# A change to a kernel

A Trainium2 kernel in Tile for eight cores. Each change is traced through the code before it is run; then its result is given, and at the end why.

## The inputs

From the reference program:

~~~python
kernel_name = 'mk_xattn_seq_d2_seqx_r2_ea539b'
~~~

The reference program's inputs, by name, type and shape, before any split over the cores:

~~~text
x: bfloat16 [4, 1024, 512]
ctx_768: bfloat16 [4, 1024, 384]
L0_xattn_Wq: bfloat16 [512, 1024]
L0_xattn_Wk: bfloat16 [384, 1024]
L0_xattn_Wv: bfloat16 [384, 1024]
L0_xattn_Wo: bfloat16 [1024, 512]
L0_xattn_bo: bfloat16 [512]
L0_xattn_gamma: bfloat16 [512]
L0_xattn_beta: bfloat16 [512]
L1_xattn_norm_w: bfloat16 [512]
L1_xattn_wq: bfloat16 [512, 512]
L1_xattn_wkv: bfloat16 [384, 1024]
L1_xattn_wout: bfloat16 [512, 512]
~~~

## The kernel

This version passes the check below.

~~~python
import ml_dtypes
import numpy as np
from collections import deque
from contextlib import ExitStack
from concourse import bass, mybir
from concourse.libnrt import PhysicalAddress, logical_to_physical_core_id
from concourse.kernels.custom_comms.operand import get_peer_info
F32 = mybir.dt.float32
BF = mybir.dt.bfloat16
ALU = mybir.AluOpType
ACTF = mybir.ActivationFunctionType
AX = mybir.AxisListType
ET = mybir.EngineType
P = 128
SHIFT = 30.0
RMIN, RMAX = 1e-36, 1e30
GROUPS = [list(range(8))]
def input_shard_spec():
    return {
        "x": (("core_a", "core_b"), "hbm", None),
        "ctx_768": (("core_a", "core_b"), "hbm", None),
    }
def _rope_tables():
    inv_freq = 1.0 / 10000.0 ** (np.arange(0, 32, 2, dtype=np.float32) / 32)
    t = np.arange(1024, dtype=np.float32)
    fr = np.einsum("i,j->ij", t, inv_freq).astype(np.float32)
    c, s = np.cos(fr), np.sin(fr)
    return np.ascontiguousarray(np.concatenate([c, c, -s, s], axis=-1).astype(ml_dtypes.bfloat16))
def _phys(arm, rank):
    base = arm.logical - arm.logical % 8
    phys = logical_to_physical_core_id(base + rank, arm.node_id_4)
    return PhysicalAddress.from_phys(phys, node_id=arm.node_id_4)
def _peer(arm, sender, rank):
    return get_peer_info(sender, _phys(arm, rank))
def kernel(tc, ins, outs):
    nc = tc.nc
    out = outs[0]
    pid = nc.sync.partition_id()
    half = pid % 2
    x_d = ins["x"].rearrange("a t d -> (a t) d")
    ctx_d = ins["ctx_768"].rearrange("a t d -> (a t) d")
    rope = nc.inline_tensor(_rope_tables(), name="rope_tab")
    ident_d = nc.inline_tensor(np.eye(128).astype(ml_dtypes.bfloat16), name="ident_tab")
    with ExitStack() as es:
        sb = es.enter_context(tc.tile_pool(name="sb", bufs=1))
        wk2 = es.enter_context(tc.tile_pool(name="wk2", bufs=2))
        pP = es.enter_context(tc.tile_pool(name="pP", bufs=6))
        psS = es.enter_context(tc.psum_pool(name="psS", bufs=3))
        psA = es.enter_context(tc.psum_pool(name="psA", bufs=1))
        psM = es.enter_context(tc.psum_pool(name="psM", bufs=1))
        mhalf = sb.tile([P, 16], F32, name="mhalf")
        nc.gpsimd.memset(mhalf[:], -0.5)
        ident = sb.tile([P, P], BF, name="ident")
        gb = sb.tile([P, 8], F32, name="gb")
        gam, bet = gb[:, 0:4], gb[:, 4:8]
        nw = sb.tile([P, 4], F32, name="nw")
        bo = sb.tile([P, 512], BF, name="bo")
        x_sb = sb.tile([P, 4, 512], BF, name="x_sb")
        ctx_sb = sb.tile([P, 4, 384], BF, name="ctx_sb")
        wk_sb = sb.tile([P, 3, 1024], BF, name="wk_sb")
        wq_sb = sb.tile([P, 4, 1024], BF, name="wq_sb", tag="wq")
        wv_sb = sb.tile([P, 3, 1024], BF, name="wv_sb")
        wo_sb = sb.tile([P, 8, 512], BF, name="wo_sb")
        w1q_sb = sb.tile([P, 4, 512], BF, name="w1q_sb")
        w1kv_sb = sb.tile([P, 3, 1024], BF, name="w1kv_sb")
        w1o_sb = sb.tile([P, 4, 512], BF, name="w1o_sb")
        rtab = sb.tile([P, 4, 4, 16], BF, name="rtab")
        x_r = x_d[:, :].rearrange("(n p) d -> p n d", p=P)
        ctx_r = ctx_d[:, :].rearrange("(n p) d -> p n d", p=P)
        wk_r = ins["L0_xattn_Wk"].rearrange("(k p) n -> p k n", p=P)
        wq_r = ins["L0_xattn_Wq"].rearrange("(k p) n -> p k n", p=P)
        wv_r = ins["L0_xattn_Wv"].rearrange("(k p) n -> p k n", p=P)
        small = sb.tile([P, 12], BF, name="small")
        nc.sync.dma_start(x_sb[:, 0:2, :], x_r[:, 0:2, :])
        nc.scalar.dma_start(ident[:], ident_d[:, :])
        nc.scalar.dma_start(ctx_sb[:], ctx_r)
        with nc.allow_non_contiguous_dma(reason="small"):
            nc.sync.dma_start(small[:, 0:4], ins["L0_xattn_gamma"].rearrange("(k p) -> p k", p=P))
            nc.sync.dma_start(small[:, 4:8], ins["L0_xattn_beta"].rearrange("(k p) -> p k", p=P))
        nc.sync.dma_start(wk_sb[:, :, 0:256], wk_r[:, :, 0:256])
        nc.scalar.dma_start(wq_sb[:, :, 0:256], wq_r[:, :, 0:256])
        nc.sync.dma_start(wv_sb[:, :, 0:512], wv_r[:, :, 0:512])
        nc.sync.dma_start(wk_sb[:, :, 256:1024], wk_r[:, :, 256:1024])
        nc.sync.dma_start(wq_sb[:, :, 256:1024], wq_r[:, :, 256:1024])
        nc.sync.dma_start(x_sb[:, 2:4, :], x_r[:, 2:4, :])
        nc.sync.dma_start(wv_sb[:, :, 512:1024], wv_r[:, :, 512:1024])
        with nc.allow_non_contiguous_dma(reason="small"):
            nc.sync.dma_start(small[:, 8:12], ins["L1_xattn_norm_w"].rearrange("(k p) -> p k", p=P))
        nc.sync.dma_start(bo[:], ins["L0_xattn_bo"].rearrange("(o n) -> o n", o=1).broadcast_to([P, 512]))
        nc.sync.dma_start(rtab[:].rearrange("p n a b -> p n (a b)"),
                          rope[bass.ds(half * 512, 512), :].rearrange("(n p) c -> p n c", p=P))
        nc.sync.dma_start(w1kv_sb[:], ins["L1_xattn_wkv"].rearrange("(k p) n -> p k n", p=P))
        nc.sync.dma_start(wo_sb[:], ins["L0_xattn_Wo"].rearrange("(k p) n -> p k n", p=P))
        nc.sync.dma_start(w1q_sb[:], ins["L1_xattn_wq"].rearrange("(k p) n -> p k n", p=P))
        nc.sync.dma_start(w1o_sb[:], ins["L1_xattn_wout"].rearrange("(k p) n -> p k n", p=P))
        KN, VN = 4 * 512, 4 * 8 * 65
        ctxT = sb.tile([P, 3, 512], BF, name="ctxT")
        hT = sb.tile([P, 4, 512], BF, name="hT", tag="hT")
        KVo = [sb.tile([P, KN + VN], BF, name=f"KVo{g}") for g in range(2)]
        KVr = [sb.tile([P, KN + VN], BF, name=f"KVr{g}") for g in range(2)]
        QT = sb.tile([P, 8, 512], BF, name="QT")
        part = sb.tile([P, 8, 260], F32, name="part", tag="part")
        cur = {}
        def alloc_o():
            cur["O"] = sb.tile([P, 4, 1024], BF, name="O", tag="O")
            cur["OT"] = sb.tile([P, 8, 512], BF, name="OT", tag="OT")
        alloc_o()
        x1 = sb.tile([P, 4, 512], F32, name="x1")
        K1N, V1N = 4 * 512, 4 * 16 * 33
        KV1o = sb.tile([P, K1N + V1N], BF, name="KV1o")
        KV1r = sb.tile([P, K1N + V1N], BF, name="KV1r")
        Q1z = sb.tile([P, 4, 4, 2, 128], BF, name="Q1z")
        q1t = sb.tile([P, 4, 2, 512], BF, name="q1t")
        k1n = sb.tile([P, 4, 512], BF, name="k1n", tag="k1n")
        rec = sb.tile([P, 128], F32, name="rec")
        R0 = rec[:, 0:64].rearrange("p (h q) -> p h q", q=4)
        R1 = rec[:, 64:128].rearrange("p (q h) -> p q h", q=4)
        okm = sb.tile([P, 128], BF, name="okm")
        ok = sb.tile([P, 2], F32, name="ok")
        okb = sb.tile([P, 2], BF, name="okb")
        okall = sb.tile([P, 8, 2], BF, name="okall")
        okc = sb.tile([P, 1], BF, name="okc")
        ones = sb.tile([P, 1], BF, name="ones")
        nc.vector.memset(ones[:], 1.0)
        count = sb.tile([1, 1], mybir.dt.int32, name="count")
        def kt_ap(t, g, p4):
            return t[g][:, p4 * 512:(p4 + 1) * 512]
        def v_ap(t, g):
            return t[g][:, KN:KN + VN].rearrange("p (k h d) -> p k h d", k=4, d=65)
        def v1_ap(t):
            return t[:, K1N:K1N + V1N].rearrange("p (k h d) -> p k h d", k=4, d=33)
        for g in range(2):
            nc.vector.memset(v_ap(KVo, g)[:, :, :, 64:65], 1.0)
        nc.vector.memset(v1_ap(KV1o)[:, :, :, 32:33], 1.0)
        def ring(name, shape, dt):
            return psS.tile(shape, dt, name=name, tag="S")
        def mbank(name, shape, dt):
            return psM.tile(shape, dt, name=name, tag="M")
        def ecopy(eng, dst, src):
            if eng == "a":
                nc.scalar.copy(dst, src)
            else:
                nc.vector.tensor_copy(dst, src)
        st = sb.tile([P, 4, 6], F32, name="st")
        mv = sb.tile([P, 4, 2], F32, name="mv")
        rstd = sb.tile([P, 4], F32, name="rstd")
        xh = sb.tile([P, 4, 512], BF, name="xh", tag="xh")
        def layernorm(b):
            for n in (2 * b, 2 * b + 1):
                nc.vector.bn_stats(st[:, n, :], x_sb[:, n, :])
                nc.vector.bn_aggr(mv[:, n, :], st[:, n, :])
            sl = slice(2 * b, 2 * b + 2)
            nc.vector.tensor_scalar(rstd[:, sl], mv[:, sl, 1], 1e-5, None, ALU.add)
            nc.gpsimd.tensor_tensor(rstd[:, sl], rstd[:, sl], mhalf[:, 0:2], ALU.pow)
            for n in (2 * b, 2 * b + 1):
                nc.vector.tensor_scalar(xh[:, n, :], x_sb[:, n, :], mv[:, n, 0:1], rstd[:, n:n + 1],
                                        ALU.subtract, ALU.mult)
        man = tc.manual_schedule(engines={ET.PE, ET.Activation, ET.DVE, ET.Pool})
        man.__enter__()
        warm = sb.tile([P, 512], BF, name="warm", tag="raw0")
        nc.vector.memset(warm[:], 0.0)
        wps = ring("warm", [P, 512], F32)
        for _ in range(9):
            nc.tensor.matmul(wps[:], lhsT=warm[:, 0:P], rhs=warm[:], start=True, stop=True)
        layernorm(0)
        nc.gpsimd.tensor_copy(gb[:], small[:, 0:8])
        def t_ctx():
            pa = ring("tp", [P, 1024], BF)
            pb = ring("tp", [P, 512], BF)
            for k in range(3):
                for n in range(4):
                    t, c = (pa, k * 4 + n) if k < 2 else (pb, n)
                    nc.tensor.transpose(t[:, c * P:(c + 1) * P], ctx_sb[:, n, k * P:(k + 1) * P], ident[:])
            nc.scalar.copy(ctxT[:, 0:2, :].rearrange("p k c -> p (k c)"), pa[:])
            nc.scalar.copy(ctxT[:, 2, :], pb[:])
        def h_evac(b, k, src, e):
            o = hT[:, k, b * 256:(b + 1) * 256]
            if e == "a":
                nc.scalar.activation(o, src, ACTF.Identity, bias=bet[:, k:k + 1], scale=gam[:, k:k + 1])
            else:
                nc.vector.tensor_scalar(o, src, gam[:, k:k + 1], bet[:, k:k + 1], ALU.mult, ALU.add)
        def t_h0():
            ps = [ring("tp", [P, 512], BF) for _ in range(2)]
            for n in range(2):
                for k in range(4):
                    nc.tensor.transpose(ps[k % 2][:, (k // 2) * 256 + n * P:(k // 2) * 256 + (n + 1) * P],
                                        xh[:, n, k * P:(k + 1) * P], ident[:])
            for k in range(4):
                h_evac(0, k, ps[k % 2][:, (k // 2) * 256:(k // 2 + 1) * 256], "va"[k % 2])
        def t_h1():
            ps = mbank("tp", [P, 1024], BF)
            for k in range(4):
                for n in range(2):
                    nc.tensor.transpose(ps[:, (k * 2 + n) * P:(k * 2 + n + 1) * P],
                                        xh[:, 2 + n, k * P:(k + 1) * P], ident[:])
            for k in range(4):
                h_evac(1, k, ps[:, k * 256:(k + 1) * 256], "v")
            yield 0
        def q_proj(b, p0, np_, e, al=mbank):
            ps = al("qp", [P, np_, 256], F32)
            for i in range(np_):
                p = p0 + i
                for k in range(4):
                    nc.tensor.matmul(ps[:, i, :], lhsT=wq_sb[:, k, p * P:(p + 1) * P],
                                     rhs=hT[:, k, b * 256:(b + 1) * 256], start=(k == 0), stop=(k == 3))
                if i < np_ - 1:
                    yield 1
            ecopy(e, QT[:, p0:p0 + np_, b * 256:(b + 1) * 256], ps[:])
            yield 0
        def k_proj(p0, np_, e, al=mbank):
            ps = al("kp", [P, np_, 512], F32)
            for i in range(np_):
                p = p0 + i
                for k in range(3):
                    nc.tensor.matmul(ps[:, i, :], lhsT=wk_sb[:, k, p * P:(p + 1) * P],
                                     rhs=ctxT[:, k, :], start=(k == 0), stop=(k == 2))
                if i < np_ - 1:
                    yield 1
            o = (p0 % 4) * 512
            ecopy(e, KVo[p0 // 4][:, o:o + 512 * np_], ps[:].rearrange("p a c -> p (a c)"))
            yield 0
        def v_proj(kt0, g, e):
            ps = ring("vp", [P, 2, 512], F32)
            for i in range(2):
                kt = kt0 + i
                for k in range(3):
                    nc.tensor.matmul(ps[:, i, :], lhsT=ctxT[:, k, kt * P:(kt + 1) * P],
                                     rhs=wv_sb[:, k, g * 512:(g + 1) * 512], start=(k == 0), stop=(k == 2))
            ecopy(e, v_ap(KVo, g)[:, kt0:kt0 + 2, :, 0:64], ps[:].rearrange("p a (h d) -> p a h d", d=64))
            yield 0
        def ot_tr(b, g, al=mbank):
            ps = al("otp", [P, 4, 256], BF)
            for i in range(4):
                p = 4 * g + i
                for n in range(2):
                    nc.tensor.transpose(ps[:, i, n * P:(n + 1) * P], cur["O"][:, 2 * b + n, p * P:(p + 1) * P], ident[:])
            nc.vector.tensor_copy(cur["OT"][:, 4 * g:4 * g + 4, b * 256:(b + 1) * 256], ps[:])
            yield 0
        rst = sb.tile([P, 4, 6], F32, name="rst")
        rmv = sb.tile([P, 4, 2], F32, name="rmv")
        rr = sb.tile([P, 4], F32, name="rr")
        xn = sb.tile([P, 4, 512], BF, name="xn", tag="xh")
        xnT = sb.tile([P, 4, 512], BF, name="xnT")
        def wo_proj(q):
            ps = mbank("wo", [P, 512], F32)
            for p in range(8):
                nc.tensor.matmul(ps[:], lhsT=cur["OT"][:, p, q * P:(q + 1) * P], rhs=wo_sb[:, p, :],
                                 start=(p == 0), stop=(p == 7))
                if p % 2 and p < 7:
                    yield 1
            nc.vector.scalar_tensor_tensor(x1[:, q, :], ps[:], 0.125, x1[:, q, :], ALU.mult, ALU.add)
            def post():
                nc.vector.bn_stats(rst[:, q, :], x1[:, q, :])
                nc.vector.bn_aggr(rmv[:, q, :], rst[:, q, :])
                yield 1
                nc.vector.scalar_tensor_tensor(rr[:, q:q + 1], rmv[:, q, 0:1], rmv[:, q, 0:1], rmv[:, q, 1:2],
                                               ALU.mult, ALU.add)
                nc.vector.tensor_scalar(rr[:, q:q + 1], rr[:, q:q + 1], 1e-5, None, ALU.add)
                nc.gpsimd.tensor_tensor(rr[:, q:q + 1], rr[:, q:q + 1], mhalf[:, 0:1], ALU.pow)
                yield 2
                nc.vector.tensor_scalar(xn[:, q, :], x1[:, q, :], rr[:, q:q + 1], None, ALU.mult)
            vq.append([0, post(), ("xn", q)])
            yield 0
        def xn_tr(q, al=mbank):
            ps = al("tp", [P, 512], BF)
            for k in range(4):
                nc.tensor.transpose(ps[:, k * P:(k + 1) * P], xn[:, q, k * P:(k + 1) * P], ident[:])
            nc.vector.tensor_copy(xnT[:, :, q * P:(q + 1) * P], ps[:].rearrange("p (k c) -> p k c", k=4))
            yield 0
        done = set()
        vq = deque()
        def rope_norm(raw, tab, write, qscale):
            t1 = wk2.tile([P, 512], BF, name="t1", tag="t1")
            t2 = wk2.tile([P, 512], BF, name="t2", tag="t2")
            ss = wk2.tile([P, 16], F32, name="ss", tag="ss")
            rnb = wk2.tile([P, 16], BF, name="rnb", tag="rnb")
            r4 = raw[:].rearrange("p (h a d) -> p h a d", a=2, d=16)
            o4 = t2[:].rearrange("p (h a d) -> p h a d", a=2, d=16)
            cosb = tab[:, 0:2, :].rearrange("p a d -> p (a d)").unsqueeze(1).broadcast_to([P, 16, 32])
            nsb = tab[:, 2, :].unsqueeze(1).broadcast_to([P, 16, 16])
            psb = tab[:, 3, :].unsqueeze(1).broadcast_to([P, 16, 16])
            nc.vector.tensor_tensor(t1[:].rearrange("p (h d) -> p h d", d=32),
                                    raw[:].rearrange("p (h d) -> p h d", d=32), cosb, ALU.mult)
            nc.vector.tensor_tensor(o4[:, :, 0, :], r4[:, :, 1, :], nsb, ALU.mult)
            nc.vector.tensor_tensor(o4[:, :, 1, :], r4[:, :, 0, :], psb, ALU.mult)
            yield 1
            nc.vector.tensor_tensor(t1[:], t1[:], t2[:], ALU.add)
            nc.vector.tensor_tensor(t2[:], t1[:], t1[:], ALU.mult)
            yield 1
            nc.vector.tensor_reduce(ss[:], t2[:].rearrange("p (h d) -> p h d", d=32), AX.X, ALU.add)
            nc.vector.tensor_scalar(ss[:], ss[:], 1e-24, qscale, ALU.max, ALU.mult)
            nc.gpsimd.tensor_tensor(rnb[:], ss[:], mhalf[:], ALU.pow)
            yield 4
            write(t1, rnb)
        def k1_proj(kt, e):
            ps = ring("k1p", [P, 512], F32)
            for k in range(3):
                nc.tensor.matmul(ps[:], lhsT=ctxT[:, k, kt * P:(kt + 1) * P], rhs=w1kv_sb[:, k, 0:512],
                                 start=(k == 0), stop=(k == 2))
            def wr(t1, rnb):
                nc.vector.tensor_tensor(k1n[:, kt, :].rearrange("p (h d) -> p h d", d=32),
                                        t1[:].rearrange("p (h d) -> p h d", d=32),
                                        rnb[:].unsqueeze(2).broadcast_to([P, 16, 32]), ALU.mult)
            kv = wk2.tile([P, 512], BF, name="raw", tag="raw")
            ecopy(e, kv[:], ps[:])
            vq.append([0, rope_norm(kv, rtab[:, kt], wr, 1.0), ("k1", kt)])
            yield 0
        def v1_proj(kt, e):
            ps = mbank("v1p", [P, 512], F32)
            for k in range(3):
                nc.tensor.matmul(ps[:], lhsT=ctxT[:, k, kt * P:(kt + 1) * P], rhs=w1kv_sb[:, k, 512:1024],
                                 start=(k == 0), stop=(k == 2))
            ecopy(e, v1_ap(KV1o)[:, kt, :, 0:32], ps[:].rearrange("p (h d) -> p h d", d=32))
            yield 0
        def k1_tr(kt):
            ps = mbank("k1t", [P, 4, P], BF)
            for t in range(4):
                nc.tensor.transpose(ps[:, t, :], k1n[:, kt, t * P:(t + 1) * P], ident[:])
            nc.vector.tensor_copy(KV1o[:, 0:K1N].rearrange("p (t c) -> p t c", t=4)[:, :, kt * P:(kt + 1) * P], ps[:])
            yield 0
        def q1_proj(q):
            ps = mbank("q1p", [P, 512], F32)
            for k in range(4):
                nc.tensor.matmul(ps[:], lhsT=xnT[:, k, q * P:(q + 1) * P], rhs=w1q_sb[:, k, :],
                                 start=(k == 0), stop=(k == 3))
                if k == 1:
                    yield 1
            def wr(t1, rnb):
                for par in range(2):
                    nc.vector.tensor_tensor(
                        q1t[:, q, par, :].rearrange("p (h a d) -> p h a d", a=2, d=32)[:, :, par, :],
                        t1[:].rearrange("p (h a d) -> p h a d", a=2, d=32)[:, :, par, :],
                        rnb[:].rearrange("p (h a) -> p h a", a=2)[:, :, par].unsqueeze(2).broadcast_to([P, 8, 32]),
                        ALU.mult)
            raw = wk2.tile([P, 512], BF, name="raw", tag="raw")
            nc.vector.tensor_copy(raw[:], ps[:])
            vq.append([0, rope_norm(raw, rtab[:, q], wr, 1.0 / 32.0), ("q1", q)])
            yield 0
        def q1_tr(q, al=mbank):
            ps = al("q1tp", [P, 1024], BF)
            for i in range(8):
                t, par = i // 2, i % 2
                nc.tensor.transpose(ps[:, i * P:(i + 1) * P], q1t[:, q, par, t * P:(t + 1) * P], ident[:])
            nc.vector.tensor_copy(Q1z[:, q].rearrange("p t a c -> p (t a c)"), ps[:])
            yield 0
        O1 = sb.tile([P, 4, 512], BF, name="O1", tag="k1n")
        O1T = sb.tile([P, 4, 512], BF, name="O1T")
        yb = sb.tile([P, 4, 512], BF, name="yb")
        evs = {}
        def o1_tr(q, al=mbank):
            ps = al("o1t", [P, 512], BF)
            for k in range(4):
                nc.tensor.transpose(ps[:, k * P:(k + 1) * P], O1[:, q, k * P:(k + 1) * P], ident[:])
            nc.vector.tensor_copy(O1T[:, :, q * P:(q + 1) * P], ps[:].rearrange("p (k c) -> p k c", k=4))
            yield 0
        def w1o_proj(q):
            ps = mbank("w1o", [P, 512], F32)
            for k in range(4):
                nc.tensor.matmul(ps[:], lhsT=O1T[:, k, q * P:(q + 1) * P], rhs=w1o_sb[:, k, :],
                                 start=(k == 0), stop=(k == 3))
                if k == 1:
                    yield 1
            nc.vector.tensor_tensor(yb[:, q, :], ps[:], x1[:, q, :], ALU.add)
            yield 0
        def check(c, i):
            nc.vector.tensor_scalar(okm[:, c], rec[:, c], RMIN, None, ALU.is_ge)
            nc.vector.scalar_tensor_tensor(okm[:, c], rec[:, c], RMAX, okm[:, c], ALU.is_le, ALU.mult)
            nc.vector.tensor_reduce(ok[:, i:i + 1], okm[:, c], AX.X, ALU.min)
        def share_flags():
            nc.vector.tensor_tensor(okb[:], ok[:, 0:1].broadcast_to([P, 2]), ok[:, 1:2].broadcast_to([P, 2]), ALU.min)
            with tc.collective(replica_groups=GROUPS, shared_outs=[okall[:]], sems=1, stream="flags") as cc:
                inc = cc.remote_dma_broadcast_einops(okall[:], okb[:], remote_sem=cc.sems[0], repeat="R p f -> S p R f")
                cc.wait_inc(cc.sems[0], inc, acquire=[okall[:]])
        def count_flags():
            nc.vector.tensor_reduce(okc[:], okall[:].rearrange("p r f -> p (r f)"), AX.X, ALU.min)
            ps = psA.tile([1, 1], F32, name="cnt", tag="acc")
            nc.tensor.matmul(ps[:], lhsT=okc[:], rhs=ones[:], start=True, stop=True)
            nc.vector.tensor_copy(count[:], ps[:])
        last = {}
        def last_part(u, tr):
            for k in (2 * u, 2 * u + 1):
                nc.tensor.transpose(tr[:, (k % 2) * P:(k % 2 + 1) * P], O1[:, 3, k * P:(k + 1) * P], ident[:])
            nc.vector.tensor_copy(O1T[:, 2 * u:2 * u + 2, 384:512], tr[:].rearrange("p (k c) -> p k c", k=2))
        def last_mm(u, c):
            for k in (2 * u, 2 * u + 1):
                nc.tensor.matmul(last["ps"][:, c], lhsT=O1T[:, k, 384:512], rhs=w1o_sb[:, k, c],
                                 start=(u == 0 and k == 0 and c.start == 0), stop=(k == 3), skip_group_check=True)
        halves = slice(0, 256), slice(256, 512)
        def last_head():
            last_part(0, ring("o1t", [P, 256], BF))
            last["ps"] = mbank("w1o", [P, 512], F32)
            last_mm(0, slice(0, 512))
        def last_tail():
            last_part(1, ring("o1t", [P, 256], BF))
            check(slice(112, 128), 1)
            share_flags()
            for c in halves:
                last_mm(1, c)
                nc.vector.tensor_tensor(yb[:, 3, c], last["ps"][:, c], x1[:, 3, c], ALU.add)
            send_out(3, halves)
        o5 = out.rearrange("b (h n p) d -> (b h) n p d", h=2, p=P)
        evs = {}
        def out_buf(q):
            evs[q] = sb.tile([P, 7, 512], BF, name=f"ev{q}", tag=("wq", "part", "OT", "O")[q])
        def send_out(q, parts=(slice(0, 512),), name="out"):
            out_buf(q)
            ev = evs[q]
            with tc.collective(replica_groups=GROUPS, shared_outs=[ev[:, :, c] for c in parts], sems=len(parts),
                               stream=f"{name}{q}") as cc:
                for arm in tc.SwitchCoreId([ET.Pool, ET.SP], n=128):
                    r = arm.logical % 8
                    pr = _peer(arm, arm.pa, 0) if r else None
                    if not r:
                        cc.wait_entry_barrier(synchronizes=[])
                        inc = sum(bin(_peer(arm, _phys(arm, k), 0).peer_dma_mask).count("1") for k in range(1, 8))
                    for c, sem in zip(parts, cc.sems):
                        if r:
                            cc.remote_dma(ev[:, r - 1, c], yb[:, q, c], remote_sem=sem, pid=pr.peer_pid,
                                          routing_id=pr.peer_routing_id, dma_engine_mask=pr.peer_dma_mask)
                        else:
                            nc.sync.dma_start(o5[0, q, :, c], yb[:, q, c])
                            cc.wait_inc(sem, inc, acquire=[ev[:, :, c]])
                            nc.sync.dma_start(o5[1:8, q, :, c].rearrange("r p d -> p r d"), ev[:, :, c])
        def pair_send(pieces, name):
            with tc.collective(replica_groups=GROUPS, shared_outs=[d[:] for d, _ in pieces],
                               sems=len(pieces), stream=name) as cc:
                for arm in tc.SwitchCoreId([ET.Pool], n=128):
                    pr = _peer(arm, arm.pa, (arm.logical % 8) ^ 1)
                    for (d, s), sem in zip(pieces, cc.sems):
                        cc.remote_dma(d[:], s[:], remote_sem=sem, pid=pr.peer_pid, routing_id=pr.peer_routing_id,
                                      dma_engine_mask=pr.peer_dma_mask)
                        cc.wait_inc(sem, bin(pr.peer_dma_mask).count("1"), acquire=[d[:]])
        def send_kv(g):
            pair_send([(KVr[g], KVo[g])], f"kv{g}")
        def send_kv1():
            pair_send([(KV1r, KV1o)], "l1")
        chunks = []
        for p in range(8):
            for kp in range(2):
                chunks.append(("A", 0, p, kp))
        for p in range(8):
            for kp in range(2, 4):
                chunks.append(("B", 0, p, kp))
        for p in range(8):
            for kp in range(4):
                chunks.append(("C", 1, p, kp))
        for q in range(4):
            for tp in range(2):
                for kt in range(8):
                    chunks.append(("D", q, tp, kt))
        n = len(chunks)
        st_S, st_P, acc = {}, {}, {}
        def src0(kt):
            return (KVo, kt) if kt < 4 else (KVr, kt - 4)
        def S(i):
            kind, b, u, kk = chunks[i]
            s = psS.tile([P, 2, 512], F32, name="S", tag="S")
            if kind != "D":
                for j in range(2):
                    T, kt = src0(2 * kk + j)
                    for h in range(2):
                        r = slice(64 * h, 64 * h + 64)
                        nc.tensor.matmul(s[:, h, j * 256:(j + 1) * 256],
                                         lhsT=kt_ap(T, u // 4, u % 4)[r, kt * P:(kt + 1) * P],
                                         rhs=QT[r, u, b * 256:(b + 1) * 256], start=True, stop=True,
                                         skip_group_check=True)
            else:
                T, kt = (KV1o, kk) if kk < 4 else (KV1r, kk - 4)
                for h in range(2):
                    r = slice(64 * h, 64 * h + 64)
                    for tt in range(2):
                        c = (2 * u + tt) * 512 + kt * P
                        nc.tensor.matmul(s[:, h, tt * 256:(tt + 1) * 256], lhsT=T[r, c:c + P],
                                         rhs=Q1z[r, b, 2 * u + tt].rearrange("p a c -> p (a c)"),
                                         start=True, stop=True, skip_group_check=True)
            st_S[i] = s
        def E(i):
            kind = chunks[i][0]
            pt = pP.tile([P, 2, 512], BF, name="Pt", tag="Pt")
            nc.scalar.activation(pt[:], st_S.pop(i)[:], ACTF.Exp, bias=(0.0 if kind == "D" else -SHIFT))
            st_P[i] = pt
        def A(i):
            kind, b, u, kk = chunks[i]
            pt = st_P.pop(i)
            if kind != "D":
                first, last = kk == (2 if kind == "B" else 0), kk == (1 if kind == "A" else 3)
                if first:
                    acc[0] = psA.tile([P, 512], F32, name="acc", tag="acc")
                a = acc[0]
                for j in range(2):
                    T, kt = src0(2 * kk + j)
                    for h in range(2):
                        for q in range(2):
                            o = (h * 2 + q) * 65
                            nc.tensor.matmul(a[:, o:o + 65],
                                             lhsT=pt[:, h, j * 256 + q * P:j * 256 + (q + 1) * P],
                                             rhs=v_ap(T, u // 4)[:, kt, 2 * (u % 4) + h, :],
                                             start=(first and j == 0 and h == 0 and q == 0),
                                             stop=(last and j == 1), skip_group_check=True)
                if last:
                    if kind == "A":
                        nc.vector.tensor_copy(part[:, u, :], a[:, 0:260])
                        return
                    t = a
                    if kind == "B":
                        t = wk2.tile([P, 260], F32, name="tot", tag="tot")
                        nc.vector.tensor_tensor(t[:], a[:, 0:260], part[:, u, :], ALU.add)
                    tv = t[:, 0:260].rearrange("p (h q d) -> p h q d", h=2, d=65)
                    rc = R0[:, 2 * u:2 * u + 2, 2 * b:2 * b + 2]
                    nc.vector.reciprocal(rc, tv[:, :, :, 64])
                    nc.vector.tensor_tensor(
                        cur["O"][:, 2 * b:2 * b + 2, u * P:(u + 1) * P].rearrange("p q (h d) -> p h q d", h=2),
                        tv[:, :, :, 0:64], rc.unsqueeze(3).broadcast_to([P, 2, 2, 64]), ALU.mult)
            else:
                if kk == 0:
                    acc[0] = psA.tile([P, 512], F32, name="acc", tag="acc")
                a = acc[0]
                T, kt = (KV1o, kk) if kk < 4 else (KV1r, kk - 4)
                for i in range(8):
                    tt, h, par = i // 4, (i // 2) % 2, i % 2
                    c = tt * 256 + par * P
                    nc.tensor.matmul(a[:, i * 33:(i + 1) * 33], lhsT=pt[:, h, c:c + P],
                                     rhs=v1_ap(T)[:, kt, 8 * u + i, :],
                                     start=(kk == 0 and i == 0), stop=(kk == 7), skip_group_check=True)
                if kk == 7:
                    tv = a[:, 0:264].rearrange("p (h d) -> p h d", d=33)
                    rc = R1[:, b, 8 * u:8 * u + 8]
                    nc.vector.reciprocal(rc, tv[:, :, 32])
                    nc.vector.tensor_tensor(
                        O1[:, b, u * 256:(u + 1) * 256].rearrange("p (h d) -> p h d", d=32),
                        tv[:, :, 0:32], rc.unsqueeze(2).broadcast_to([P, 8, 32]), ALU.mult)
        def run(g):
            if g is not None:
                for _ in g:
                    pass
        def x1_init(q):
            nc.gpsimd.tensor_tensor(x1[:, q, :], x_sb[:, q, :], bo[:], ALU.add)
        def w1q_scale(k):
            nc.gpsimd.tensor_scalar(w1q_sb[:, k, :], w1q_sb[:, k, :], nw[:, k:k + 1], 0.0, ALU.mult, ALU.add)
        def q1t_zero():
            nc.gpsimd.tensor_copy(nw[:], small[:, 8:12])
            nc.gpsimd.memset(q1t[:], 0.0)
        slots = {}
        def at(slot, fn, *a, step=0, q=1):
            slots.setdefault(slot, []).append((fn, a, step, q))
        at(0, v_proj, 2, 0, "a", q=0)
        at(0, k_proj, 2, 1, "v")
        at(0, q_proj, 0, 2, 2, "v", ring, q=0)
        at(1, layernorm, 1)
        at(2, k_proj, 3, 1, "v")
        at(3, v_proj, 0, 1, "a", q=0)
        at(3, q1t_zero)
        at(4, k_proj, 4, 1, "v")
        at(4, q_proj, 0, 4, 2, "v", ring, q=0)
        at(4, send_kv, 0)
        at(6, k_proj, 5, 1, "v")
        at(7, v_proj, 2, 1, "a", q=0)
        at(8, k_proj, 6, 1, "v")
        at(8, q_proj, 0, 6, 2, "v", ring, q=0)
        at(10, k_proj, 7, 1, "v")
        at(11, t_h1)
        at(12, k1_proj, 0, "v", q=0)
        at(13, send_kv, 1)
        at(15, v1_proj, 0, "a")
        at(16, k1_proj, 1, "v", q=0)
        at(19, v1_proj, 1, "a")
        at(20, q_proj, 1, 0, 2, "a", ring, q=0)
        at(22, k1_proj, 2, "v", q=0)
        at(24, k1_tr, 0)
        at(25, v1_proj, 2, "a")
        at(26, k1_proj, 3, "v", q=0)
        at(29, ot_tr, 0, 0)
        at(30, q_proj, 1, 2, 2, "a", ring, q=0)
        at(31, k1_tr, 1)
        at(33, ot_tr, 0, 1)
        at(34, wo_proj, 0, step=1)
        at(39, v1_proj, 3, "a")
        at(40, k1_tr, 2)
        at(41, k1_tr, 3)
        at(41, send_kv1)
        at(42, q_proj, 1, 4, 2, "a", ring, q=0)
        at(43, xn_tr, 0)
        at(44, q1_proj, 0, step=1)
        at(48, q_proj, 1, 6, 2, "a", ring, q=0)
        at(49, ot_tr, 1, 0)
        at(50, wo_proj, 1, step=1)
        at(57, q1_tr, 0)
        at(58, xn_tr, 1)
        at(59, q1_proj, 1, step=1)
        at(65, ot_tr, 1, 1, ring, q=0)
        at(66, wo_proj, 2, step=1)
        at(71, wo_proj, 3, step=2)
        at(73, q1_tr, 1, ring, q=0)
        at(77, xn_tr, 2, ring, q=0)
        at(78, q1_proj, 2, step=2)
        at(82, o1_tr, 0, ring, q=0)
        at(82, w1o_proj, 0, step=2)
        at(85, send_out, 0)
        at(85, xn_tr, 3, ring, q=0)
        at(86, q1_proj, 3, step=2)
        at(89, q1_tr, 2, ring, q=0)
        at(98, o1_tr, 1, ring, q=0)
        at(99, q1_tr, 3, ring, q=0)
        at(100, w1o_proj, 1, step=2)
        at(103, send_out, 1)
        at(114, o1_tr, 2, ring, q=0)
        at(116, w1o_proj, 2, step=2)
        at(119, send_out, 2)
        at(121, last_head)
        at(119, check, slice(0, 112), 0)
        for i in range(4):
            at((13, 18, 22, 26)[i], x1_init, i)
            at(29 + 2 * i, w1q_scale, i)
        needs = {k1_tr: "k1", q1_tr: "q1", xn_tr: "xn"}
        queues = deque(), deque()
        def bg(slot):
            for fn, a, step, q in slots.pop(slot, ()):
                queues[q].append([fn, a, step, slot])
            for run_q in queues:
                while run_q and run_q[0][3] <= slot:
                    it = run_q[0]
                    if it[0] in needs and (needs[it[0]], it[1][0]) not in done:
                        break
                    if it[0] is not None:
                        it[1], it[0] = it[0](*it[1]), None
                    while it[1] is not None and next(it[1], 0):
                        if it[2]:
                            it[3] = slot + it[2]
                            break
                    else:
                        run_q.popleft()
            j = slot + 1
            if slot % 2 == 0 and (j < 32 or (j < 64 and j % 4 == 3) or j % 8 == 7):
                return
            for job in vq:
                if job[0] <= slot:
                    w = next(job[1], 0)
                    job[0] = slot + w
                    if not w:
                        vq.remove(job)
                        done.add(job[2])
                    break
        def exact_head(lhsT, ks, vs, d, o):
            s = ring("xs", [P, 1024], F32)
            for i, k in enumerate(ks):
                nc.tensor.matmul(s[:, i * 512:(i + 1) * 512], lhsT=lhsT, rhs=k, start=True, stop=True)
            nmx = wk2.tile([P, 1], F32, name="nmx", tag="nmx")
            den = wk2.tile([P, 1], F32, name="den", tag="den")
            nc.vector.tensor_reduce(nmx[:], s[:], AX.X, ALU.max, negate=True)
            pe = pP.tile([P, 1024], BF, name="pe", tag="Pt")
            nc.scalar.activation(pe[:], s[:], ACTF.Exp, bias=nmx[:], accum_out=den[:])
            nc.vector.reciprocal(den[:], den[:])
            tp = ring("xt", [P, 1024], BF)
            for k in range(8):
                nc.tensor.transpose(tp[:, k * P:(k + 1) * P], pe[:, k * P:(k + 1) * P], ident[:])
            pt = pP.tile([P, 1024], BF, name="pet", tag="Pt")
            nc.vector.tensor_copy(pt[:], tp[:])
            a = psA.tile([P, 64], F32, name="xa", tag="acc")
            for k in range(8):
                nc.tensor.matmul(a[:, 0:d], lhsT=pt[:, k * P:(k + 1) * P], rhs=vs[k], start=(k == 0), stop=(k == 7))
            nc.vector.tensor_scalar(o, a[:, 0:d], den[:], None, ALU.mult)
        def exact():
            def flush():
                while vq:
                    job = vq.popleft()
                    for _ in job[1]:
                        pass
            alloc_o()
            for q in range(4):
                nc.vector.tensor_tensor(x1[:, q, :], x_sb[:, q, :], bo[:], ALU.add)
                for h in range(16):
                    u, r = h // 2, slice(64 * (h % 2), 64 * (h % 2) + 64)
                    exact_head(QT[r, u, q * P:(q + 1) * P], [kt_ap(T, u // 4, u % 4)[r, :] for T in (KVo, KVr)],
                               [v_ap(T, u // 4)[:, k, h % 8, 0:64] for T in (KVo, KVr) for k in range(4)], 64,
                               cur["O"][:, q, h * 64:(h + 1) * 64])
            for b in range(2):
                for g in range(2):
                    run(ot_tr(b, g))
            for q in range(4):
                run(wo_proj(q))
                flush()
                run(xn_tr(q))
                run(q1_proj(q))
                flush()
                run(q1_tr(q))
                for h in range(16):
                    t, r, par = h // 4, slice(64 * ((h // 2) % 2), 64 * ((h // 2) % 2) + 64), h % 2
                    exact_head(Q1z[r, q, t, par, :], [T[r, t * 512:(t + 1) * 512] for T in (KV1o, KV1r)],
                               [v1_ap(T)[:, k, h, 0:32] for T in (KV1o, KV1r) for k in range(4)], 32,
                               O1[:, q, h * 32:(h + 1) * 32])
                run(o1_tr(q))
                run(w1o_proj(q))
            for q in range(4):
                send_out(q, name="exact")
        t_ctx()
        t_h0()
        run(k_proj(0, 1, "a"))
        run(q_proj(0, 0, 1, "v", ring))
        S(0)
        E(0)
        S(1)
        E(1)
        run(k_proj(1, 1, "a"))
        run(q_proj(0, 1, 1, "v", ring))
        run(v_proj(0, 0, "v"))
        nper = n // 2
        for m in range(nper):
            for j in (2 * m + 2, 2 * m + 3):
                if j < n:
                    S(j)
                    E(j)
            bg(2 * m)
            for j in (2 * m, 2 * m + 1):
                A(j)
            bg(2 * m + 1)
        assert not slots and not any(queues) and not vq
        last_tail()
        count_flags()
        with tc.If(nc.values_load(count[0:1, 0:1], min_val=0, max_val=P) < P):
            exact()
        man.__exit__(None, None, None)
~~~

## The check

Each version is built for the chip and then run in the instruction-level simulator with its race detector on. The run must end, and the outputs must be finite and agree with the reference within bounds. A version can fail by a data race, a semaphore race, a deadlock, NaN or inf, wrong values, a read of memory that it has not written, or a refusal by the build. The simulator fills memory that was never written with NaN and refuses most reads of bytes that still belong to an earlier tile. Tile gives a tile its slot at its first write; tiles of one tag take their slots in the order in which the code first writes them, while other ready work may be reordered; a deadlock over slots is found when the kernel is built. The race detector takes semaphore waits and drains, with what follows from them, as order. Queue order serves between TensorE's matmuls and transposes, except in the row-tile case below; on another engine it does not order a compute instruction's write after an earlier compute instruction's read, whatever the distance. It also counts as data races, when nothing orders them, two engines on one PSUM bank and 32-partition quadrant, reads included; two matmuls from different row tiles of one tiling mode into one bank and quadrant; and two Pool instructions in which different Q7 cores both read or both write the same 16 partitions, the cores being counted from each operand's start partition. A wait on an engine's compute instruction covers its earlier compute instructions. Most reads of SBUF or PSUM bytes last written under another tensor's name are refused, padding included.

## Change 1, to the kernel above

~~~diff
--- before.py
+++ after.py
@@ -109,8 +109,8 @@
         K1N, V1N = 4 * 512, 4 * 16 * 33
         KV1o = sb.tile([P, K1N + V1N], BF, name="KV1o")
         KV1r = sb.tile([P, K1N + V1N], BF, name="KV1r")
-        Q1z = sb.tile([P, 4, 4, 2, 128], BF, name="Q1z")
-        q1t = sb.tile([P, 4, 2, 512], BF, name="q1t")
+        Q1T = sb.tile([P, 4, 4, 128], BF, name="Q1T")
+        q1n = sb.tile([P, 4, 512], BF, name="q1n")
         k1n = sb.tile([P, 4, 512], BF, name="k1n", tag="k1n")
         rec = sb.tile([P, 128], F32, name="rec")
         R0 = rec[:, 0:64].rearrange("p (h q) -> p h q", q=4)
@@ -326,22 +326,18 @@
                 if k == 1:
                     yield 1
             def wr(t1, rnb):
-                for par in range(2):
-                    nc.vector.tensor_tensor(
-                        q1t[:, q, par, :].rearrange("p (h a d) -> p h a d", a=2, d=32)[:, :, par, :],
-                        t1[:].rearrange("p (h a d) -> p h a d", a=2, d=32)[:, :, par, :],
-                        rnb[:].rearrange("p (h a) -> p h a", a=2)[:, :, par].unsqueeze(2).broadcast_to([P, 8, 32]),
-                        ALU.mult)
+                nc.vector.tensor_tensor(q1n[:, q, :].rearrange("p (h d) -> p h d", d=32),
+                                        t1[:].rearrange("p (h d) -> p h d", d=32),
+                                        rnb[:].unsqueeze(2).broadcast_to([P, 16, 32]), ALU.mult)
             raw = wk2.tile([P, 512], BF, name="raw", tag="raw")
             nc.vector.tensor_copy(raw[:], ps[:])
             vq.append([0, rope_norm(raw, rtab[:, q], wr, 1.0 / 32.0), ("q1", q)])
             yield 0
         def q1_tr(q, al=mbank):
-            ps = al("q1tp", [P, 1024], BF)
-            for i in range(8):
-                t, par = i // 2, i % 2
-                nc.tensor.transpose(ps[:, i * P:(i + 1) * P], q1t[:, q, par, t * P:(t + 1) * P], ident[:])
-            nc.vector.tensor_copy(Q1z[:, q].rearrange("p t a c -> p (t a c)"), ps[:])
+            ps = al("q1tp", [P, 4, 128], BF)
+            for t in range(4):
+                nc.tensor.transpose(ps[:, t, :], q1n[:, q, t * P:(t + 1) * P], ident[:])
+            nc.vector.tensor_copy(Q1T[:, q], ps[:])
             yield 0
         O1 = sb.tile([P, 4, 512], BF, name="O1", tag="k1n")
         O1T = sb.tile([P, 4, 512], BF, name="O1T")
@@ -435,45 +431,49 @@
         def send_kv1():
             pair_send([(KV1r, KV1o)], "l1")
         chunks = []
+        def unit(kind, b, u, ks):
+            chunks.extend((kind, b, u, k) for k in ks)
         for p in range(8):
-            for kp in range(2):
-                chunks.append(("A", 0, p, kp))
+            unit("A", 0, p, range(2))
         for p in range(8):
-            for kp in range(2, 4):
-                chunks.append(("B", 0, p, kp))
-        for p in range(8):
-            for kp in range(4):
-                chunks.append(("C", 1, p, kp))
-        for q in range(4):
-            for tp in range(2):
-                for kt in range(8):
-                    chunks.append(("D", q, tp, kt))
+            unit("B", 0, p, range(2, 4))
+        for c in "C0 C1 C2 C3 C4 C5 D00 C6 C7 D01 D10 D11 D20 D21 D30 D31".split():
+            if c[0] == "C":
+                unit("C", 1, int(c[1]), range(4))
+            else:
+                unit("D", int(c[1]), int(c[2]), range(8))
         n = len(chunks)
+        ends = {i for i in range(n) if i + 1 == n or chunks[i][:3] != chunks[i + 1][:3]}
         st_S, st_P, acc = {}, {}, {}
         def src0(kt):
             return (KVo, kt) if kt < 4 else (KVr, kt - 4)
+        def src1(kt):
+            return (KV1o, kt) if kt < 4 else (KV1r, kt - 4)
         def S(i):
             kind, b, u, kk = chunks[i]
             s = psS.tile([P, 2, 512], F32, name="S", tag="S")
-            if kind != "D":
-                for j in range(2):
-                    T, kt = src0(2 * kk + j)
-                    for h in range(2):
-                        r = slice(64 * h, 64 * h + 64)
-                        nc.tensor.matmul(s[:, h, j * 256:(j + 1) * 256],
-                                         lhsT=kt_ap(T, u // 4, u % 4)[r, kt * P:(kt + 1) * P],
-                                         rhs=QT[r, u, b * 256:(b + 1) * 256], start=True, stop=True,
-                                         skip_group_check=True)
-            else:
-                T, kt = (KV1o, kk) if kk < 4 else (KV1r, kk - 4)
+            for j in range(2):
+                T, kt = src0(2 * kk + j)
                 for h in range(2):
                     r = slice(64 * h, 64 * h + 64)
-                    for tt in range(2):
-                        c = (2 * u + tt) * 512 + kt * P
-                        nc.tensor.matmul(s[:, h, tt * 256:(tt + 1) * 256], lhsT=T[r, c:c + P],
-                                         rhs=Q1z[r, b, 2 * u + tt].rearrange("p a c -> p (a c)"),
+                    nc.tensor.matmul(s[:, h, j * 256:(j + 1) * 256],
+                                     lhsT=kt_ap(T, u // 4, u % 4)[r, kt * P:(kt + 1) * P],
+                                     rhs=QT[r, u, b * 256:(b + 1) * 256], start=True, stop=True,
+                                     skip_group_check=True)
+            st_S[i] = s
+        def S1(i):
+            _, b, u, kk = chunks[i]
+            s = [psS.tile([P, 2, 512], F32, name="S", tag="S") for _ in range(2)]
+            for j in range(2):
+                T, kt = src1(kk + j)
+                for tt in range(2):
+                    c = (2 * u + tt) * 512 + kt * P
+                    o = j * 256 + tt * P
+                    for g in range(4):
+                        r = slice(32 * g, 32 * g + 32)
+                        nc.tensor.matmul(s[g // 2][:, g % 2, o:o + P], lhsT=T[r, c:c + P], rhs=Q1T[r, b, 2 * u + tt, :],
                                          start=True, stop=True, skip_group_check=True)
-            st_S[i] = s
+            st_S[i], st_S[i + 1] = s
         def E(i):
             kind = chunks[i][0]
             pt = pP.tile([P, 2, 512], BF, name="Pt", tag="Pt")
@@ -515,13 +515,15 @@
                 if kk == 0:
                     acc[0] = psA.tile([P, 512], F32, name="acc", tag="acc")
                 a = acc[0]
-                T, kt = (KV1o, kk) if kk < 4 else (KV1r, kk - 4)
-                for i in range(8):
-                    tt, h, par = i // 4, (i // 2) % 2, i % 2
-                    c = tt * 256 + par * P
-                    nc.tensor.matmul(a[:, i * 33:(i + 1) * 33], lhsT=pt[:, h, c:c + P],
-                                     rhs=v1_ap(T)[:, kt, 8 * u + i, :],
-                                     start=(kk == 0 and i == 0), stop=(kk == 7), skip_group_check=True)
+                for j in range(2):
+                    T, kt = src1(kk - kk % 2 + j)
+                    for tt in range(2):
+                        for h in range(2):
+                            i, c = 4 * tt + 2 * (kk % 2) + h, j * 256 + tt * P
+                            nc.tensor.matmul(a[:, i * 33:(i + 1) * 33], lhsT=pt[:, h, c:c + P],
+                                             rhs=v1_ap(T)[:, kt, 8 * u + i, :],
+                                             start=(kk == 0 and j + tt + h == 0), stop=(kk >= 6 and j == 1),
+                                             skip_group_check=True)
                 if kk == 7:
                     tv = a[:, 0:264].rearrange("p (h d) -> p h d", d=33)
                     rc = R1[:, b, 8 * u:8 * u + 8]
@@ -537,9 +539,8 @@
             nc.gpsimd.tensor_tensor(x1[:, q, :], x_sb[:, q, :], bo[:], ALU.add)
         def w1q_scale(k):
             nc.gpsimd.tensor_scalar(w1q_sb[:, k, :], w1q_sb[:, k, :], nw[:, k:k + 1], 0.0, ALU.mult, ALU.add)
-        def q1t_zero():
+        def nw_cast():
             nc.gpsimd.tensor_copy(nw[:], small[:, 8:12])
-            nc.gpsimd.memset(q1t[:], 0.0)
         slots = {}
         def at(slot, fn, *a, step=0, q=1):
             slots.setdefault(slot, []).append((fn, a, step, q))
@@ -549,7 +550,7 @@
         at(1, layernorm, 1)
         at(2, k_proj, 3, 1, "v")
         at(3, v_proj, 0, 1, "a", q=0)
-        at(3, q1t_zero)
+        at(3, nw_cast)
         at(4, k_proj, 4, 1, "v")
         at(4, q_proj, 0, 4, 2, "v", ring, q=0)
         at(4, send_kv, 0)
@@ -563,51 +564,51 @@
         at(13, send_kv, 1)
         at(15, v1_proj, 0, "a")
         at(16, k1_proj, 1, "v", q=0)
-        at(19, v1_proj, 1, "a")
-        at(20, q_proj, 1, 0, 2, "a", ring, q=0)
-        at(22, k1_proj, 2, "v", q=0)
-        at(24, k1_tr, 0)
-        at(25, v1_proj, 2, "a")
-        at(26, k1_proj, 3, "v", q=0)
-        at(29, ot_tr, 0, 0)
-        at(30, q_proj, 1, 2, 2, "a", ring, q=0)
-        at(31, k1_tr, 1)
+        at(18, v1_proj, 1, "a")
+        at(20, k1_proj, 2, "v", q=0)
+        at(22, k1_tr, 0)
+        at(23, q_proj, 1, 0, 2, "a", ring, q=0)
+        at(25, k1_proj, 3, "v", q=0)
+        at(26, v1_proj, 2, "a")
+        at(28, k1_tr, 1)
+        at(30, ot_tr, 0, 0)
+        at(31, v1_proj, 3, "a")
         at(33, ot_tr, 0, 1)
         at(34, wo_proj, 0, step=1)
-        at(39, v1_proj, 3, "a")
-        at(40, k1_tr, 2)
-        at(41, k1_tr, 3)
-        at(41, send_kv1)
-        at(42, q_proj, 1, 4, 2, "a", ring, q=0)
+        at(31, q_proj, 1, 2, 2, "a", ring, q=0)
+        at(38, k1_tr, 2)
+        at(41, q_proj, 1, 4, 2, "a", ring, q=0)
+        at(42, k1_tr, 3)
+        at(42, send_kv1)
         at(43, xn_tr, 0)
         at(44, q1_proj, 0, step=1)
-        at(48, q_proj, 1, 6, 2, "a", ring, q=0)
         at(49, ot_tr, 1, 0)
-        at(50, wo_proj, 1, step=1)
-        at(57, q1_tr, 0)
-        at(58, xn_tr, 1)
-        at(59, q1_proj, 1, step=1)
-        at(65, ot_tr, 1, 1, ring, q=0)
-        at(66, wo_proj, 2, step=1)
-        at(71, wo_proj, 3, step=2)
-        at(73, q1_tr, 1, ring, q=0)
-        at(77, xn_tr, 2, ring, q=0)
-        at(78, q1_proj, 2, step=2)
-        at(82, o1_tr, 0, ring, q=0)
-        at(82, w1o_proj, 0, step=2)
-        at(85, send_out, 0)
-        at(85, xn_tr, 3, ring, q=0)
-        at(86, q1_proj, 3, step=2)
-        at(89, q1_tr, 2, ring, q=0)
-        at(98, o1_tr, 1, ring, q=0)
-        at(99, q1_tr, 3, ring, q=0)
+        at(53, q_proj, 1, 6, 2, "a", ring, q=0)
+        at(53, q1_tr, 0)
+        at(57, wo_proj, 1, step=1)
+        at(66, xn_tr, 1)
+        at(67, q1_proj, 1, step=1)
+        at(73, ot_tr, 1, 1)
+        at(74, wo_proj, 2, step=1)
+        at(77, q1_tr, 1)
+        at(81, o1_tr, 0)
+        at(82, xn_tr, 2)
+        at(83, q1_proj, 2, step=1)
+        at(85, wo_proj, 3, step=1)
+        at(89, w1o_proj, 0, step=1)
+        at(91, send_out, 0)
+        at(92, q1_tr, 2)
+        at(94, xn_tr, 3)
+        at(95, q1_proj, 3, step=1)
+        at(98, o1_tr, 1)
         at(100, w1o_proj, 1, step=2)
         at(103, send_out, 1)
-        at(114, o1_tr, 2, ring, q=0)
-        at(116, w1o_proj, 2, step=2)
-        at(119, send_out, 2)
+        at(106, q1_tr, 3)
+        at(113, o1_tr, 2)
+        at(115, w1o_proj, 2, step=2)
+        at(118, send_out, 2)
+        at(119, check, slice(0, 112), 0)
         at(121, last_head)
-        at(119, check, slice(0, 112), 0)
         for i in range(4):
             at((13, 18, 22, 26)[i], x1_init, i)
             at(29 + 2 * i, w1q_scale, i)
@@ -630,7 +631,7 @@
                     else:
                         run_q.popleft()
             j = slot + 1
-            if slot % 2 == 0 and (j < 32 or (j < 64 and j % 4 == 3) or j % 8 == 7):
+            if slot % 2 == 0 and j in ends:
                 return
             for job in vq:
                 if job[0] <= slot:
@@ -684,8 +685,8 @@
                 flush()
                 run(q1_tr(q))
                 for h in range(16):
-                    t, r, par = h // 4, slice(64 * ((h // 2) % 2), 64 * ((h // 2) % 2) + 64), h % 2
-                    exact_head(Q1z[r, q, t, par, :], [T[r, t * 512:(t + 1) * 512] for T in (KV1o, KV1r)],
+                    t, r = h // 4, slice(32 * (h % 4), 32 * (h % 4) + 32)
+                    exact_head(Q1T[r, q, t, :], [T[r, t * 512:(t + 1) * 512] for T in (KV1o, KV1r)],
                                [v1_ap(T)[:, k, h, 0:32] for T in (KV1o, KV1r) for k in range(4)], 32,
                                O1[:, q, h * 32:(h + 1) * 32])
                 run(o1_tr(q))
@@ -705,8 +706,13 @@
         run(v_proj(0, 0, "v"))
         nper = n // 2
         for m in range(nper):
-            for j in (2 * m + 2, 2 * m + 3):
-                if j < n:
+            j = 2 * m + 2
+            if j < n and chunks[j][0] == "D":
+                S1(j)
+                E(j)
+                E(j + 1)
+            elif j < n:
+                for j in (j, j + 1):
                     S(j)
                     E(j)
             bg(2 * m)
~~~

### Trace

1. The hunks, in order:
   - `Q1z`, `q1t` become `Q1T` [P,4,4,128] and `q1n` [P,4,512], both smaller.
   - `wr` in `q1_proj` is one full write of `q1n[:, q, :]`. `q1_tr` does four transposes into one psM bank, then one copy to `Q1T[:, q]`.
   - The chunk list moves D00 before C6 and D01 after C7. `ends` and `src1` are new.
   - `S` keeps A/B/C only. `S1` fills two psS tiles with K=32 matmuls.
   - `A` for D remaps heads and keys.
   - `q1t_zero` loses its memset and becomes `nw_cast`.
   - The slot table moves, and the vq skip rule uses `ends`.
   - `exact` uses 32-row slices. The main loop calls `S1`.

2. Head layout. `q1n` block t holds heads 4t..4t+3, so after the transpose rows 32g..32g+31 of `Q1T[:, q, t]` are head 4t+g. `KV1o` has the same rows from `k1_tr`. With t=2u+tt the head is 8u+4tt+g. `S1` puts group g in `s[g // 2][:, g % 2, ...]`, and `A` takes `i = 4 * tt + 2 * (kk % 2) + h` from chunk kk, so g=2(kk%2)+h, head 8u+i. Columns `j * 256 + tt * P` agree on both sides. Keys: `src1(kk - kk % 2 + j)` in `A` for an odd kk is the pair that `S1` used at kk-1. The mapping is consistent. `wr` now writes all 512 columns, so the removed memset leaves nothing unwritten.

3. Do two row tiles meet in one bank? Each s tile is [P,2,512] F32, 4 KiB, two banks. g=0,1 take the banks of s[0], g=2,3 those of s[1]. Within one `S1`, each bank receives four matmuls from one row group only. A previous tenant of the slot was read by ScalarE or VectorE, and that read waited on the matmuls; the slot's release makes TensorE wait on the read. So old and new row tiles are ordered by semaphores. `E(j)` reads s[0]'s banks, and matmuls to s[1] go elsewhere. This closes.

4. Are operands at partition 96 legal? The Trainium skill's TensorE page lists row positions 0/32/64/96 for slices of `lhsT`/`rhs`, and reports 4× row packing with K=32. Both operands start at the same partition, 32g. Outputs are 128 columns of one bank.

5. Accumulation in `A`, unit D. `start` is true only for kk=0, j=tt=h=0: the first matmul into that acc bank. It clears the bank's bits on all quadrants (M=128). i=0,1,4,5 first write in chunk 0, i=2,3,6,7 in chunk 1; both find clear bits and overwrite, then add for later keys. This is the PSUM page's idiom of one `first_mm` and disjoint columns. Each D unit ends at kk=7 with the evacuation, before C6 takes a new `acc`.

6. Timeline of chunks: A 0–15, B 16–31, C0–C5 32–55, D00 56–63, C6 64–67, C7 68–71, D01 72–79, D10 80–87, D11 88–95, D20 96–103, D21 104–111, D30 112–119, D31 120–127. All D units start on even indices with eight chunks, so every `S1` gets an even kk. `S1(j)` is traced before bg(j-2). Hence `Q1T` q must be written by slots 53, 77, 93 and 109.

7. K1 jobs, vq on odd slots below 32, steps 1,1,4,end. Job 0 (slot 12): 13, 15, 17, done 21. Job 1 (16): 19, 23, 25, done 29. Job 2 (20): 27, 31, 32, done 36. Job 3 (25): 33, 35 (34 skipped), 37, done 41. `k1_tr` 0 runs at 22; `k1_tr` 1, due 28, is blocked and runs at 30, with `w1q_scale` 0 behind it; `k1_tr` 2 at 38; `k1_tr` 3 and `send_kv1` at 42. All v1_proj calls are in by 31. So KV1o is complete before the send and before `S1(56)`; `S1(60)` follows the send.

8. q=0. `ot_tr(0,1)` at 33 follows A(31), which comes before bg(31). `wo_proj` 0 yields at 34, 35, 36, ends 37; `w1q_scale` 3 follows at 37. Its job: 39, 40, done 43 (42 skipped). `xn_tr` 0, due 43, is blocked, since the queues run before vq; it runs at 44 with the first half of `q1_proj` 0, which ends 45. The q1 job: 45, 47, 48 (+4), done 52. `q1_tr` 0 at 53 passes its `needs` test, the last permitted slot. It closes with no slack.

9. q=1. `wo_proj` 1: 57–60. xn job 60, 61, done 63. `xn_tr` 66, `q1_proj` 67–68, q1 job 68, 69, 71 (70 skipped), done 75. `wo_proj` 2 occupies the queue 74–76 and ends at 77, and `q1_tr` 1 runs in the same bg(77). Again exactly in time.

10. q=2: xn job 77, 79, done 81; `xn_tr` 82; `q1_proj` 83–84; q1 job 84, 85, 87, done 91; `q1_tr` 92, against 93. q=3: `wo_proj` 85–88; xn job 88, 89, done 92; `xn_tr` 94; `q1_proj` 95–96; q1 job 96, 97, 98, done 103; `q1_tr` 106, against 109. The final assert finds queues and vq empty.

11. Other moved reads. `q_proj(1, ...)` at 23, 31, 41, 53 precedes S(32), S(40), S(48), S(64), traced before bg 30, 38, 46, 62. `ot_tr(1,0)` at 49 follows C3 (47); `ot_tr(1,1)` at 73 follows C7 (71). `o1_tr` at 81, 98, 113 follows the units ending 79, 95, 111. `check(0:112)` at 119 covers rec columns of q 0–2; D30's columns start at 112. `last_head` at 121 follows chunk 119.

12. Can slots deadlock? Ring has three tiles; `S1` takes two whose earlier readers were all issued before. Ring users with `yield 1` have step 0, so they finish in one bg. Step users hold psM, but queue 1 is serial and queue 0 uses only ring. `t1`, `t2` with two buffers: job 2 starts at 27 after job 0 ended at 21; job 3 at 33 after job 1 ended at 29. `raw` tile 3 at 25 reuses one read at 19. `O1` first writes at A(63), after `k1n`'s last read at 42. ev0 takes wq's slot at 91, after the last q_proj at 53; ev2 takes OT's at 118, after 88. No cycle appears.

13. Pool and collectives. Removing the memset leaves the `nw` copy, which precedes all scaling. `send_kv1` at 42 waits for the peer's symmetric send; the pow feeding it (slot 37) is ahead on Pool. In `send_out` 0, rank 0 waits on sends that need no later Pool work of rank 0. These close.

14. Weighing: no fault met. The riskiest new access is the read of `Q1T` in `S1(56)` and `S1(80)`, closed by `q1_tr` running in bg(53) and bg(77), each the last slot before the read; next come the 32-row tiles, closed by `s[g // 2][:, g % 2, o:o + P]` giving each its own bank. The forecast is a pass.

Verdict before the run: it passes the check (chance of passing: 85 in 100).

### Result

The version passed the check.

## Why change 1 passed

A near version read memory that it had not written, or went out of bounds:

~~~text
concourse.bass_interp.WorkerFailure: Worker process crashed during simulation: 1 (exit code 1), 2 (exit code 1), 3 (exit code 1), 4 (exit code 1), 5 (exit code 1), 6 (exit code 1), 7 (exit code 1), 8 (exit code 1)
Worker 1 raised RuntimeError: Attempt to read data for sbuf tensor Q1T_163 (id: 35) accessed memory that's uninitialized
(The other workers' errors are in this exception's `raised`, and on stderr.)
~~~

From that version to this one:

~~~diff
--- before.py
+++ after.py
@@ -572,5 +572,5 @@
         at(26, v1_proj, 2, "a")
         at(28, k1_tr, 1)
-        at(29, ot_tr, 0, 0)
+        at(30, ot_tr, 0, 0)
         at(31, v1_proj, 3, "a")
         at(33, ot_tr, 0, 1)
@@ -578,12 +578,12 @@
         at(31, q_proj, 1, 2, 2, "a", ring, q=0)
         at(38, k1_tr, 2)
-        at(40, k1_tr, 3)
-        at(40, send_kv1)
         at(41, q_proj, 1, 4, 2, "a", ring, q=0)
+        at(42, k1_tr, 3)
+        at(42, send_kv1)
         at(43, xn_tr, 0)
         at(44, q1_proj, 0, step=1)
         at(49, ot_tr, 1, 0)
-        at(51, q1_tr, 0)
         at(53, q_proj, 1, 6, 2, "a", ring, q=0)
+        at(53, q1_tr, 0)
         at(57, wo_proj, 1, step=1)
         at(66, xn_tr, 1)
@@ -591,18 +591,18 @@
         at(73, ot_tr, 1, 1)
         at(74, wo_proj, 2, step=1)
-        at(75, q1_tr, 1)
-        at(79, wo_proj, 3, step=2)
+        at(77, q1_tr, 1)
         at(81, o1_tr, 0)
-        at(83, xn_tr, 2)
-        at(84, q1_proj, 2, step=2)
-        at(87, w1o_proj, 0, step=2)
-        at(90, send_out, 0)
-        at(91, q1_tr, 2)
-        at(92, xn_tr, 3)
-        at(93, q1_proj, 3, step=2)
-        at(97, o1_tr, 1)
-        at(99, w1o_proj, 1, step=2)
+        at(82, xn_tr, 2)
+        at(83, q1_proj, 2, step=1)
+        at(85, wo_proj, 3, step=1)
+        at(89, w1o_proj, 0, step=1)
+        at(91, send_out, 0)
+        at(92, q1_tr, 2)
+        at(94, xn_tr, 3)
+        at(95, q1_proj, 3, step=1)
+        at(98, o1_tr, 1)
+        at(100, w1o_proj, 1, step=2)
         at(103, send_out, 1)
-        at(104, q1_tr, 3)
+        at(106, q1_tr, 3)
         at(113, o1_tr, 2)
         at(115, w1o_proj, 2, step=2)
~~~

The rule comes from the code: `S1(j)` is traced before bg(j-2), so `Q1T` block q must be written by bg(53), bg(77), bg(93) and bg(109). Each queue is first-in, first-out, and `q1_tr` waits at its head until its `vq` job is in `done`.

In this version `q1_tr` runs at 53, 77, 92 and 106. For q=2, `xn_tr` runs at 82 and `at(83, q1_proj, 2, step=1)` ends at 84. Its job then runs at 84, 85 and 87 (86 is skipped because 87 is in `ends`) and finishes at 91.

The near version put `at(79, wo_proj, 3, step=2)` first. That held queue 1 at 79, 81, 83 and 85. `xn_tr` 2 and the first half of `q1_proj` 2 therefore came at 85, and the second half at 87. At 87 the `xn` job of q=3 stood ahead in `vq`, so the q1 job ran at 88, 90 and 91 and finished at 95. `q1_tr` 2, due 91, came at 96, while `S1(96)` had been traced before bg(94).

The message names only `Q1T_163`. That the block is q=2 follows from the count: near blocks 0 and 1 still land at 53 and 77. Moving `wo_proj` 3 behind `q1_proj` 2, both with `step=1`, prevents this.

On a chip. No chip run of this version is shown, and a pass in the simulator leaves that open.

The trace in hindsight. The forecast was right. Steps 6 to 10 decided it: the deadlines 53, 77, 93 and 109 against `q1_tr` at 53, 77, 92 and 106. Recounted, the slot counts of steps 6 to 11 hold. Step 13 is wrong in one clause: `send_kv1` does not wait at slot 42 for the peer's send, since `cc.wait_inc` as written there only declares the count and holds no engine; this core's later accesses to `KV1r`, such as those in `S1(60)`, wait for it. Its conclusion stands. Step 14 put the risk on q=0 and q=1, which have no slack; the near version broke on q=2, which step 10 closed with "against 93". The pass settles the doubts about 32-row operands, the shared acc bank and slot cycles as far as the check goes. The `exact` branch is taken only when a flag fails; nothing printed shows that it was run.

To carry over. When a change moves work between slots of a hand-made schedule with first-in, first-out queues, compute for each tile the slot where its writer really runs, counting stepped items ahead of it and skipped job slots, and compare it with the slot where the reader is traced.
